# A change to a kernel

A Trainium2 kernel in raw Bass. Each change is traced through the code before it is run; then its result is given, and at the end why.

## The inputs

From the reference program:

~~~python
kernel_name = 'mk_sandwich_d1_jaxref_r8_2dea79'
~~~

The reference program's inputs, by name, type and shape:

~~~text
L0_attn_x: float32 [8, 256, 128]
L0_attn_Wk: float32 [128, 128]
L0_attn_bk: float32 [128]
L0_attn_Wq: float32 [128, 128]
L0_attn_bq: float32 [128]
L0_attn_Wv: float32 [128, 128]
L0_attn_bv: float32 [128]
L0_attn_Wlr: float32 [128, 1]
L0_attn_blr: float32 [1]
L0_attn_W1: float32 [128, 128]
L0_attn_b1: float32 [128]
L0_attn_W2: float32 [128, 128]
L0_attn_b2: float32 [128]
L0_ffn_ln_g: float32 [128]
L0_ffn_ln_b: float32 [128]
L0_ffn_rW: float32 [128, 8]
L0_ffn_rb: float32 [8]
L0_ffn_W1: float32 [8, 128, 256]
L0_ffn_b1: float32 [8, 256]
L0_ffn_W2: float32 [8, 256, 128]
L0_ffn_b2: float32 [8, 128]
~~~

## The kernel

This version passes the check below. Parts that the changes do not touch are left out, as marked.

~~~python
from contextlib import ExitStack
import concourse.bass as bass
from concourse import mybir
ALU = mybir.AluOpType
ACT = mybir.ActivationFunctionType
AX_X = mybir.AxisListType.X
F32 = mybir.dt.float32
F32R = mybir.dt.float32r
ENG = mybir.EngineType
P = 128
BLOCK = 512
LN_EPS = 1e-5
LR = 0.01
WD = 0.01
MAX_ALR = 0.1
ADAM_EPS = 1e-8
def widths(D, E, HF):
    packs = []
    for names in ((("Wk", D), ("Wv", D), ("W1", D), ("Wlr", D), ("blr", 1), ("vectors", 7 + E * HF // D)),
                  (("W2", D), ("W2T", D), ("Wq", D), ("rW", E), ("rb", E), ("b2", D))):
        pack, first = {}, 0
        for name, width in names:
            pack[name] = (first, width)
            first += width
        packs.append((pack, first))
    return packs
def memory_and_experts(nc, x, early, late, fW1, fW2, out):
    B, S, D = x.shape
    E, H, HF = fW1.shape
    N = B * S
    T = N // P
    NB = N // BLOCK
    TB = BLOCK // P
    C = HF // P
    assert D == P and H == P and T == NB * TB
    UNITS = NB * E * C
    UB = E * C
    PIECES = 4
    GRAD_SCALE = 2.0 * MAX_ALR / D
    x_v = x.rearrange("b s d -> (b s) d").rearrange("(p t) d -> p t d", p=P)
    out_v = out.rearrange("b s d -> (b s) d").rearrange("(p t) d -> p t d", p=P)
    with ExitStack() as ctx:
        def sb(name, shape, dt=F32):
            return ctx.enter_context(nc.sbuf_tensor(name, shape, dt))
        def sem(name):
            return ctx.enter_context(nc.semaphore(name))
        bank = [ctx.enter_context(nc.psum_tensor(f"bank{i}", [P, BLOCK], F32)) for i in range(8)]
# ... lines 48 to 83 left out
        RING, SPLIT_RING = 6, 5
# ... lines 85 to 89 left out
        lo_buf = [sb(f"lo_buf{i}", [P, BLOCK], F32R) for i in range(SPLIT_RING)]
        ident = sb("ident", [P, P])
        (early_at, early_width), (late_at, late_width) = widths(D, E, HF)
        early_sb = sb("early_sb", [P, early_width])
        late_sb = sb("late_sb", [P, late_width])
        def part(pack, at, name):
            first, width = at[name]
            return pack[:, first:first + width]
        wk_sb, wv_sb, w1_sb, wlr_b, blr_b, cols = (part(early_sb, early_at, n) for n in early_at)
        w2_sb, w2T_sb, wq_sb, rw_sb, rb_b, b2_stack = (part(late_sb, late_at, n) for n in late_at)
        BK, BQ, BV, B1, B2, G, BB, FB1 = range(8)
        w1n, w2n = sb("w1n", [P, P]), sb("w2n", [P, P])
        adam_tmp = sb("adam_tmp", [P, 2, P])
        gb = sb("gb", [P, 2, NB])
        gbs = sb("gbs", [P, 2])
        gb_tmp = sb("gb_tmp", [P, 2])
        bn = sb("bn", [P, 2])
        b2_hi = sb("b2_hi", [P, H], F32R)
        b2_lo = sb("b2_lo", [P, H], F32R)
# ... lines 109 to 114 left out
        minus_half = sb("minus_half", [P, TB])
        ramp = sb("ramp", [P, TB, E])
        lg, ex, pr, eq, oh1, oh2 = (kT[:, i * T * E:(i + 1) * T * E].rearrange("p (t e) -> p t e", e=E)
                                    for i in range(6))
        w_hi = sb("w_hi", [P, T, E], F32R)
        red = kT[:, 6 * T * E:7 * T * E].rearrange("p (i t) -> p i t", t=T)
        x_in = [sem(f"x_in{i}") for i in range(NB)]
        early_in, late_in, fw1_in, fw2_in = (sem(n) for n in ("early_in", "late_in", "fw1_in", "fw2_in"))
        out_done = sem("out_done")
        zeroed, ident_ready, half_ready, table_ready, ramp_ready, wpad_zero = (sem(n) for n in (
            "zeroed", "ident_ready", "half_ready", "table_ready", "ramp_ready", "wpad_zero"))
        sel_ready, fw_hi_done, fw_lo_done, b2hi_done, b2lo_done = (sem(n) for n in (
            "sel_ready", "fw_hi_done", "fw_lo_done", "b2hi_done", "b2lo_done"))
        dve_step = sem("dve_step")
        vpe_ready = [sem(f"vpe_ready{i}") for i in range(5)]
        rstd_ready = [sem(f"rstd_ready{i}") for i in range(5)]
        xn_ready, k_mm, kT_ready, v_mm, vT_ready, z1_mm, sig1_ready = (sem(n) for n in (
            "xn_ready", "k_mm", "kT_ready", "v_mm", "vT_ready", "z1_mm", "sig1_ready"))
        s1_done, h1_done, hv_done, alr_mm, alr_ready, z2_mm, sig2_ready, s2_done = (sem(n) for n in (
            "s1_done", "h1_done", "hv_done", "alr_mm", "alr_ready", "z2_mm", "sig2_ready", "s2_done"))
        e_done, u2_done, d2_done, dz2_done, dh1_mm, dh1_done, u1_done, d1_done, dz1_done = (
            sem(n) for n in ("e_done", "u2_done", "d2_done", "dz2_done", "dh1_mm", "dh1_done",
                             "u1_done", "d1_done", "dz1_done"))
        tr_mm, tr_out, q_mm, qT_ready, gw2_mm, gw1_mm, w2n_ready, w1n_ready, bn_ready = (
            sem(n) for n in ("tr_mm", "tr_out", "q_mm", "qT_ready", "gw2_mm", "gw1_mm",
                             "w2n_ready", "w1n_ready", "bn_ready"))
        rz1_mm, rsig1_ready, rh1_done, rz2_mm, rsig2_ready, r_done, r_tr = (sem(n) for n in (
            "rz1_mm", "rsig1_ready", "rh1_done", "rz2_mm", "rsig2_ready", "r_done", "r_tr"))
        x1_ready, zt_ready, zt_tr, zT_ready, zhi_done, zlo_done = (
            sem(n) for n in ("x1_ready", "zt_ready", "zt_tr",
                             "zT_ready", "zhi_done", "zlo_done"))
        lg_mm, lg_shift, ex_ready, w_ready, w_tr, wT_ready = (sem(n) for n in (
            "lg_mm", "lg_shift", "ex_ready", "w_ready", "w_tr", "wT_ready"))
        rs1_done, rs2_done, shift_ready, lg_read, dp_done = (sem(n) for n in (
            "rs1_done", "rs2_done", "shift_ready", "lg_read", "dp_done"))
        h_mm, g_done, wb_mm, t_done, hi_done, lo_done, y_mm = (sem(n) for n in (
            "h_mm", "g_done", "wb_mm", "t_done", "hi_done", "lo_done", "y_mm"))
        oT_ready, o_tr, y_ready, yn_done = (sem(n) for n in (
            "oT_ready", "o_tr", "y_ready", "yn_done"))
        TURNS = [("x", 0), ("x", 1), ("x", 2)]
        for w in range(NB + 1):
            TURNS += [turn for turn in (("dz2", w - 1), ("k", w), ("h1", w), ("dz1", w - 1), ("x", w + 3))
                      if 0 <= turn[1] < NB]
        def turn(kind, b):
            return TURNS.index((kind, b))
        WARM_UP = 24
        Y_TR, Y_STATS, Y_NORM = 1, 2, 5
        ROUTER, ROUTER_STEPS, EXP, EXP_PIECES, W_TR = 0, 3, 1, 6, 11
        R_TR, NORM_R, RESIDUAL, NORM_Z, Z_TR, Z_LOW = 3, 5, 8, 11, 13, 14
        RZ1, RZ2 = (0, 1, 2, 0), (3, 5, 6, 1)
        R_BANK = (4, 5, 4, 4)
        H_AHEAD, WB_AHEAD, T_AHEAD, HI_AHEAD, LO_AHEAD = 5, 4, 3, 3, 2
        def tiles(b):
            return range(TB * b, TB * b + TB)
        def cut(tensor, b):
            return tensor[:, b * BLOCK:(b + 1) * BLOCK]
        def tok(tensor, b):
            return tensor[:, TB * b:TB * b + TB, :]
        def col(i):
            return cols[:, i:i + 1]
        def bank3(i):
            return bank[i][:].rearrange("p (t d) -> p t d", d=P)
        block = ctx.enter_context(nc.Block())
        @block.sync
        def _(sp):
            def load_x(b):
                sp.dma_start(tok(x_tok, b), tok(x_v, b)).then_inc(x_in[b], 16)
            load_x(0)
            sp.dma_start(early_sb[:], early).then_inc(early_in, 16)
            load_x(1)
            load_x(2)
            sp.dma_start(late_sb[:], late).then_inc(late_in, 16)
            load_x(3)
            sp.dma_start(fW_raw[:].rearrange("p (e f) -> p e f", f=HF),
                         fW1.rearrange("e h f -> h e f")).then_inc(fw1_in, 16)
            sp.wait_ge(fw_lo_done, PIECES)
            sp.dma_start(fW_raw[:].rearrange("p (e h) -> p e h", h=H),
                         fW2.rearrange("e (c f) h -> f (e c) h", f=P)).then_inc(fw2_in, 16)
            for b in range(NB):
                sp.wait_ge(yn_done, b + 1)
                sp.dma_start(tok(out_v, b), tok(x1_tok, b)).then_inc(out_done, 16)
            sp.wait_ge(out_done, 16 * NB)
        @block.gpsimd
        def _(pool):
            pool.memset(ident[:], 0.0).then_inc(zeroed, 1)
            pool.wait_ge(zeroed, 1)
            pool.affine_select(out=ident[:], in_=ident[:], compare_op=ALU.not_equal, fill=1.0, base=0,
                               pattern=[[-1, P]], channel_multiplier=1).then_inc(ident_ready, 1)
            pool.memset(minus_half[:], -0.5).then_inc(half_ready, 1)
            pool.wait_ge(half_ready, 1)
            def rsqrt(ln, b):
                pool.wait_ge(vpe_ready[ln], b + 1)
                pool.tensor_tensor(rstd[:, ln, TB * b:TB * b + TB], vpe[:, ln, TB * b:TB * b + TB],
                                   minus_half[:], ALU.pow).then_inc(rstd_ready[ln], 1)
            rsqrt(LX, 0)
            rsqrt(LX, 1)
# ... lines 211 to 214 left out
            def split_weights(layer, piece, loaded, hi, lo):
                if piece == 0:
                    pool.wait_ge(loaded, 16)
                s = slice(piece * E * HF // PIECES, (piece + 1) * E * HF // PIECES)
                pool.tensor_scalar(hi[:, s], fW_raw[:, s], 1.0, 0.0, ALU.mult, ALU.add).then_inc(fw_hi_done, 1)
                pool.wait_ge(fw_hi_done, layer * PIECES + piece + 1)
                pool.tensor_tensor(lo[:, s], fW_raw[:, s], hi[:, s].bitcast(F32),
                                   ALU.subtract).then_inc(fw_lo_done, 1)
# ... lines 223 to 236 left out
            pool.wait_ge(ident_ready, 1)
            pool.tensor_tensor(sel[:], ident[:, 0:E], ident[:, E:2 * E], ALU.add).then_inc(sel_ready, 1)
            pool.wait_ge(late_in, 16)
            pool.tensor_scalar(b2_hi[:], b2_stack, 1.0, 0.0, ALU.mult, ALU.add).then_inc(b2hi_done, 1)
# ... lines 241 to 243 left out
            def clear_w(b):
                pool.wait_ge(rh1_done, b + 1)
                pool.memset(w_pad[:, TB * b:TB * b + TB, :], 0.0).then_inc(wpad_zero, 1)
# ... lines 247 to 256 left out
            def lo(n):
                pool.wait_ge(hi_done, n + 1)
                pool.tensor_tensor(lo_buf[n % SPLIT_RING][:], t_buf[n % RING], hi_buf[n % SPLIT_RING][:].bitcast(F32),
                                   ALU.subtract).then_inc(lo_done, 1)
# ... lines 261 to 277 left out
        def _(pe):
            def mm(out_, lhsT, rhs, start=True, stop=True):
                return pe.matmul(out_, lhsT, rhs, start=start, stop=stop)
            def transposed(kind, b, pieces):
                n = turn(kind, b)
                if n:
                    pe.wait_ge(tr_out, n)
                for i in range(TB):
                    last = pe.transpose(bank[7][:, i * P:(i + 1) * P], pieces(i), ident[:])
                last.then_inc(tr_mm, 1)
            def feature_major_x(b):
                pe.wait_ge(xn_ready, b + 1)
                transposed("x", b, lambda i: xn_tok[:, TB * b + i, :])
            def token_major(kind, source, b, ready):
                pe.wait_ge(ready, b + 1)
                transposed(kind, b, lambda i: source[:, b * BLOCK + i * P:b * BLOCK + (i + 1) * P])
            def k_product(b):
                pe.wait_ge(tr_out, turn("x", b) + 1)
                if b:
                    pe.wait_ge(kT_ready, b)
                mm(bank[1][:], wk_sb, cut(xnT, b)).then_inc(k_mm, 1)
            def q_product(b):
                pe.wait_ge(late_in, 16)
                if b:
                    pe.wait_ge(qT_ready, b)
                else:
                    pe.wait_ge(kT_ready, NB)
                mm(bank[1][:], wq_sb, cut(xnT, b)).then_inc(q_mm, 1)
            def v_product(b):
                if b:
                    pe.wait_ge(alr_ready, b)
                mm(bank[2][:], wv_sb, cut(xnT, b)).then_inc(v_mm, 1)
            def alr_product(b):
                pe.wait_ge(vT_ready, b + 1)
                mm(bank[2][:], wlr_b, cut(xnT, b)).then_inc(alr_mm, 1)
            def z1_product(b):
                pe.wait_ge(kT_ready, b + 1)
                if b:
                    pe.wait_ge(sig1_ready, b)
                    pe.wait_ge(s1_done, b)
                mm(bank[3][:], w1_sb, cut(kT, b)).then_inc(z1_mm, 1)
            def z2_product(b):
                pe.wait_ge(h1_done, b + 1)
                if b == 0:
                    pe.wait_ge(late_in, 16)
                else:
                    pe.wait_ge(sig2_ready, b)
                    pe.wait_ge(s2_done, b)
                mm(bank[5][:], w2_sb, cut(h1T, b)).then_inc(z2_mm, 1)
            def dh1_product(b):
                pe.wait_ge(dz2_done, b + 1)
                if b:
                    pe.wait_ge(dh1_done, b)
                mm(bank[6][:], w2T_sb, cut(dz2T, b)).then_inc(dh1_mm, 1)
            def gradient(into, left, right, b, kind, done):
                pe.wait_ge(tr_out, turn(kind, b) + 1)
                for t in tiles(b):
                    last = mm(into, left[:, t, :], right[:, t, :], start=(t == 0), stop=(t == T - 1))
                if b == NB - 1:
                    last.then_inc(done, 1)
            def keep_clock(count):
                for _ in range(count):
                    pe.transpose(bank[6][:, 0:P], ident[:], ident[:])
            pe.wait_ge(ident_ready, 1)
            keep_clock(WARM_UP)
            feature_major_x(0)
            pe.wait_ge(early_in, 16)
            k_product(0)
            feature_major_x(1)
            v_product(0)
            z1_product(0)
            k_product(1)
            alr_product(0)
            feature_major_x(2)
            for w in range(NB + 1):
                if w:
                    dh1_product(w - 1)
                    token_major("dz2", dz2T, w - 1, dz2_done)
                if w < NB:
                    z2_product(w)
                if w + 1 < NB:
                    v_product(w + 1)
                if w < NB:
                    token_major("k", kT, w, kT_ready)
                if w == NB:
                    q_product(w - 1)
                if w:
                    gradient(bank[0][:, 0:P], h1_tok, dz2_tok, w - 1, "dz2", gw2_mm)
                if w + 1 < NB:
                    z1_product(w + 1)
                if w < NB:
                    token_major("h1", h1T, w, h1_done)
                if w + 1 < NB:
                    alr_product(w + 1)
                if w:
                    token_major("dz1", dz1T, w - 1, dz1_done)
                if w + 2 < NB:
                    k_product(w + 2)
                if w + 3 < NB:
                    feature_major_x(w + 3)
                if 0 < w < NB:
                    q_product(w - 1)
                if w:
                    gradient(bank[4][:, 0:P], k_tok, dz1_tok, w - 1, "dz1", gw1_mm)
            def rz1_product(b):
                if b == 0:
                    pe.wait_ge(w1n_ready, 1)
                    pe.wait_ge(qT_ready, NB)
                if b == NB - 1:
                    pe.wait_ge(rs1_done, 1)
                mm(bank[RZ1[b]][:], w1n[:], cut(qT, b)).then_inc(rz1_mm, 1)
            def rz2_product(b):
                pe.wait_ge(rh1_done, b + 1)
                if b == 0:
                    pe.wait_ge(w2n_ready, 1)
                    pe.wait_ge(dh1_done, NB)
                if b == NB - 1:
                    pe.wait_ge(rs1_done, 2)
                mm(bank[RZ2[b]][:], w2n[:], cut(r_h1T, b)).then_inc(rz2_mm, 1)
            def r_transpose(b):
                pe.wait_ge(r_done, b + 1)
                if b == 1:
                    pe.wait_ge(rs2_done, 2)
                if b >= 2:
                    pe.wait_ge(lg_read, b)
                for i in range(TB):
                    last = pe.transpose(bank[R_BANK[b]][:, i * P:(i + 1) * P],
                                        rT[:, b * BLOCK + i * P:b * BLOCK + (i + 1) * P], ident[:])
                last.then_inc(r_tr, 1)
            def z_transpose(b):
                pe.wait_ge(zt_ready, b + 1)
                if b:
                    pe.wait_ge(zhi_done, b)
                else:
                    pe.wait_ge(dh1_done, NB)
                for i, t in enumerate(tiles(b)):
                    last = pe.transpose(bank[7][:, i * P:(i + 1) * P], zt_tok[:, t, :], ident[:])
                last.then_inc(zt_tr, 1)
            def logits(b):
                pe.wait_ge(zT_ready, b + 1)
                pe.wait_ge(x1_ready, b + 1)
                if b == 1:
                    pe.wait_ge(lg_read, 1)
                for i, t in enumerate(tiles(b)):
                    last = mm(bank[4][:, i * E:(i + 1) * E], zT[:, t * P:(t + 1) * P], rw_sb)
                last.then_inc(lg_mm, 1)
            def w_transpose(b):
                pe.wait_ge(w_ready, b + 1)
                if b == 0:
                    pe.wait_ge(x1_ready, 2)
                if b >= 2:
                    pe.wait_ge(y_ready, b - 1)
                elif b:
                    pe.wait_ge(wT_ready, b)
                for i, t in enumerate(tiles(b)):
                    last = pe.transpose(bank[5][:, i * P:(i + 1) * P], w_pad[:, t, :], ident[:])
                last.then_inc(w_tr, 1)
            rz1_product(0)
            rz1_product(1)
            rz2_product(0)
            rz1_product(2)
            r_transpose(0)
            rz2_product(1)
            rz1_product(3)
            rz2_product(2)
            rz2_product(3)
            r_transpose(1)
            z_transpose(0)
            logits(0)
            def product3(into, w_hi, w_lo, a_hi, a_lo, start, stop):
                mm(into, w_hi, a_hi, start=start, stop=False)
                mm(into, w_lo, a_hi, start=False, stop=False)
                return mm(into, w_hi, a_lo, start=False, stop=stop)
            def weights(n):
                j, i = divmod(n, UB)
                e = i // C
                pe.wait_ge(wT_ready, j + 1)
                if n >= 2 * C:
                    pe.wait_ge(t_done, n - C)
                mm(bank[2 + e % 2][:], sel[:, e:e + 1].to_broadcast([P, P]), cut(wT, j)).then_inc(wb_mm, 1)
            def hidden(n):
                j, i = divmod(n, UB)
                s = slice(i * P, (i + 1) * P)
                if i == 0:
                    pe.wait_ge(zhi_done, j + 1)
                    pe.wait_ge(zlo_done, j + 1)
                if n >= 2:
                    pe.wait_ge(g_done, n - 1)
                product3(bank[n % 2][:], fW1_hi[:, s], fW1_lo[:, s], cut(z_hi, j), cut(z_lo, j),
                         True, True).then_inc(h_mm, 1)
            def output(n):
                i = n % UB
                s = slice(i * H, (i + 1) * H)
                pe.wait_ge(lo_done, n + 1)
                product3(bank[6][:], fW2_hi[:, s], fW2_lo[:, s], hi_buf[n % SPLIT_RING][:], lo_buf[n % SPLIT_RING][:],
                         False, i == UB - 1).then_inc(y_mm, 1)
            def bias_term(j):
                if j:
                    pe.wait_ge(oT_ready, j)
                mm(bank[6][:], b2_hi[:], cut(wT, j), start=True, stop=False)
                mm(bank[6][:], b2_lo[:], cut(wT, j), start=False, stop=False)
            def final_transpose(b):
                pe.wait_ge(oT_ready, b + 1)
                pe.wait_ge(wT_ready, min(b + 2, NB))
                if b == NB - 1:
                    pe.wait_ge(y_ready, b)
                for i in range(TB):
                    last = pe.transpose(bank[5][:, i * P:(i + 1) * P],
                                        oT[:, b * BLOCK + i * P:b * BLOCK + (i + 1) * P], ident[:])
                last.then_inc(o_tr, 1)
            pe.wait_ge(fw_lo_done, 2 * PIECES)
            pe.wait_ge(rs1_done, NB)
            pe.wait_ge(rs2_done, NB)
            for n in range(4):
                hidden(n)
            w_transpose(0)
            pe.wait_ge(sel_ready, 1)
            pe.wait_ge(b2lo_done, 1)
            weights(0)
            weights(C)
            z_transpose(1)
            hidden(4)
            bias_term(0)
            logits(1)
            for j in range(NB):
                for i in range(UB):
                    n = j * UB + i
                    if n + H_AHEAD < UNITS:
                        hidden(n + H_AHEAD)
                    if n + WB_AHEAD < UNITS and (n + WB_AHEAD) % C == 0:
                        weights(n + WB_AHEAD)
                    if i == 0 and j:
                        bias_term(j)
                    output(n)
                    if i == Y_TR and j:
                        final_transpose(j - 1)
                    if i == R_TR and j + 2 < NB:
                        r_transpose(j + 2)
                    if i == Z_TR and j + 2 < NB:
                        z_transpose(j + 2)
                    if i == W_TR and j + 1 < NB:
                        w_transpose(j + 1)
                    if i == Z_TR + 1 and j + 2 < NB:
                        logits(j + 2)
            final_transpose(NB - 1)
        @block.scalar
        def _(act):
            def copy(dst, src, s, **kw):
                act.activation(dst, src, ACT.Identity, **kw).then_inc(s, 1)
            def sigmoid(b, product, source, into, bias, s):
                act.wait_ge(product, b + 1)
                act.activation(cut(into, b), source[:], ACT.Sigmoid, bias=bias).then_inc(s, 1)
            def transposed(kind, b, into):
                n = turn(kind, b)
                act.wait_ge(tr_mm, n + 1)
                act.activation(into, bank3(7), ACT.Identity).then_inc(tr_out, 1)
            def xnT_out(b):
                transposed("x", b, cut(xnT, b).rearrange("p (t d) -> p t d", d=P))
            def kT_out(b):
                act.wait_ge(k_mm, b + 1)
                copy(cut(kT, b), bank[1][:], kT_ready, bias=col(BK))
            def sig1_out(b):
                sigmoid(b, z1_mm, bank[3], sig1, col(B1), sig1_ready)
            def vT_out(b):
                act.wait_ge(v_mm, b + 1)
                copy(cut(vT, b), bank[2][:], vT_ready, bias=col(BV))
            def qT_out(b):
                act.wait_ge(q_mm, b + 1)
                copy(cut(qT, b), bank[1][:], qT_ready, bias=col(BQ))
            def alr_out(b):
                sigmoid(b, alr_mm, bank[2], alrT, blr_b, alr_ready)
            act.wait_ge(half_ready, 1)
            act.activation(gb_tmp[:, 0:1], minus_half[:, 0:1], ACT.Sigmoid).then_inc(table_ready, 1)
            xnT_out(0)
            act.wait_ge(early_in, 16)
            kT_out(0)
            xnT_out(1)
            vT_out(0)
            sig1_out(0)
            kT_out(1)
            alr_out(0)
            xnT_out(2)
            for w in range(NB + 1):
                if w:
                    transposed("dz2", w - 1, tok(dz2_tok, w - 1))
                if w < NB:
                    sigmoid(w, z2_mm, bank[5], sig2, col(B2), sig2_ready)
                if w + 1 < NB:
                    vT_out(w + 1)
                if w < NB:
                    transposed("k", w, tok(k_tok, w))
                if w == NB:
                    qT_out(w - 1)
                if w + 1 < NB:
                    sig1_out(w + 1)
                if w < NB:
                    transposed("h1", w, tok(h1_tok, w))
                if w + 1 < NB:
                    alr_out(w + 1)
                if w:
                    transposed("dz1", w - 1, tok(dz1_tok, w - 1))
                if w + 2 < NB:
                    kT_out(w + 2)
                if w + 3 < NB:
                    xnT_out(w + 3)
                if 0 < w < NB:
                    qT_out(w - 1)
            def rsig1_out(b):
                if b == 0:
                    act.wait_ge(bn_ready, 1)
                    act.wait_ge(dz1_done, NB)
                sigmoid(b, rz1_mm, bank[RZ1[b]], r_sig1, bn[:, 0:1], rsig1_ready)
            def rsig2_out(b):
                sigmoid(b, rz2_mm, bank[RZ2[b]], r_sig2, bn[:, 1:2], rsig2_ready)
            def zT_out(b):
                act.wait_ge(zt_tr, b + 1)
                copy(cut(zT, b), bank[7][:], zT_ready, scale=col(G), bias=col(BB))
                copy(cut(z_hi, b), bank[7][:], zhi_done, scale=col(G), bias=col(BB))
            def exponentials(b):
                act.wait_ge(lg_shift, b + 1)
                act.activation(tok(ex, b), tok(lg, b), ACT.Exp).then_inc(ex_ready, 1)
            def wT_out(b):
                act.wait_ge(w_tr, b + 1)
                copy(cut(wT, b), bank[5][:], wT_ready)
            rsig1_out(0)
            rsig1_out(1)
            rsig2_out(0)
            rsig1_out(2)
            rsig2_out(1)
            rsig1_out(3)
            rsig2_out(2)
            rsig2_out(3)
            zT_out(0)
            exponentials(0)
            def gelu(n):
                act.wait_ge(h_mm, n + 1)
                if n >= RING:
                    act.wait_ge(t_done, n - RING + 1)
                act.activation(g_buf[n % RING], bank[n % 2][:], ACT.Gelu,
                               bias=col(FB1 + n % UB)).then_inc(g_done, 1)
            def hi(n):
                act.wait_ge(t_done, n + 1)
                if n >= SPLIT_RING:
                    act.wait_ge(y_mm, n - SPLIT_RING + 1)
                copy(hi_buf[n % SPLIT_RING][:], t_buf[n % RING], hi_done)
            for n in range(4):
                gelu(n)
            wT_out(0)
            hi(0)
            zT_out(1)
            hi(1)
            gelu(4)
            hi(2)
# ... lines 631 to 646 left out
        def _(dve):
            steps = [0]
            def link(ins):
                steps[0] += 1
                count = steps[0]
                ins.then_inc(dve_step, 1)
                yield
                dve.wait_ge(dve_step, count)
            def run(*pieces):
                pieces = list(pieces)
                while pieces:
                    pieces = [p for p in pieces if next(p, "end") != "end"]
            def advance(pieces, count):
                for _ in range(count):
                    next(pieces, None)
            def span(b):
                return slice(TB * b, TB * b + TB)
            def statistics(ln, b, source):
                for i, t in enumerate(tiles(b)):
                    last = dve.bn_stats(stats[:, t, :], source(i, t))
                yield from link(last)
                for t in tiles(b):
                    last = dve.bn_aggr(mv[:, ln, t, :], stats[:, t, :])
                yield from link(last)
            def plus_eps(ln, b):
                dve.tensor_scalar(vpe[:, ln, span(b)], mv[:, ln, span(b), 1], LN_EPS, None,
                                  ALU.add).then_inc(vpe_ready[ln], 1)
            def normalise(ln, b, into, source, scale):
                for t in tiles(b):
                    last = dve.tensor_scalar(into[:, t, :], source[:, t, :], mv[:, ln, t, 0:1],
                                             scale[:, t:t + 1], ALU.subtract, ALU.mult)
                return last
            def x_stats(b):
                dve.wait_ge(x_in[b], 16)
                run(statistics(LX, b, lambda i, t: x_tok[:, t, :]))
                plus_eps(LX, b)
            def x_norm(b):
                dve.wait_ge(rstd_ready[LX], b + 1)
                normalise(LX, b, xn_tok, x_tok, rstd[:, LX, :]).then_inc(xn_ready, 1)
            def layer1(b):
                dve.wait_ge(sig1_ready, b + 1)
                dve.scalar_tensor_tensor(out=cut(s1, b), in0=bank[3][:], scalar=col(B1),
                                         in1=cut(sig1, b), op0=ALU.add, op1=ALU.mult).then_inc(s1_done, 1)
                dve.wait_ge(s1_done, b + 1)
                dve.tensor_tensor(cut(h1T, b), cut(s1, b), cut(kT, b), ALU.add).then_inc(h1_done, 1)
            def layer1_slope(b):
                dve.scalar_tensor_tensor(out=cut(u1T, b), in0=cut(s1, b), scalar=1.0, in1=cut(sig1, b),
                                         op0=ALU.subtract, op1=ALU.mult).then_inc(u1_done, 1)
            def layer2(b):
# ... lines 696 to 705 left out
                dve.scalar_tensor_tensor(out=cut(dpT, b), in0=cut(hvT, b), scalar=GRAD_SCALE,
                                         in1=cut(alrT, b), op0=ALU.mult, op1=ALU.mult).then_inc(dp_done, 1)
                dve.wait_ge(dp_done, b + 1)
                dve.wait_ge(d2_done, b + 1)
                dve.scalar_tensor_tensor(out=cut(dz2T, b), in0=cut(dpT, b), scalar=1.0, in1=cut(d2T, b),
                                         op0=ALU.mult, op1=ALU.mult,
                                         accum_out=gb[:, 1, b:b + 1]).then_inc(dz2_done, 1)
            def layer1_back(b):
                dve.wait_ge(dh1_mm, b + 1)
                dve.tensor_tensor(cut(dh1T, b), bank[6][:], cut(dpT, b), ALU.add).then_inc(dh1_done, 1)
                dve.wait_ge(dh1_done, b + 1)
                dve.wait_ge(d1_done, b + 1)
                dve.scalar_tensor_tensor(out=cut(dz1T, b), in0=cut(dh1T, b), scalar=1.0, in1=cut(d1T, b),
                                         op0=ALU.mult, op1=ALU.mult,
                                         accum_out=gb[:, 0, b:b + 1]).then_inc(dz1_done, 1)
            def adam(new, old, g, tmp, rcp, ready):
                yield from link(dve.tensor_scalar(tmp, g, -1.0, ADAM_EPS, ALU.mult, ALU.add))
                yield from link(dve.scalar_tensor_tensor(out=tmp, in0=g, scalar=ADAM_EPS, in1=tmp, op0=ALU.add,
                                              op1=ALU.max))
                yield from link(dve.reciprocal(rcp, tmp))
                yield from link(dve.scalar_tensor_tensor(out=tmp, in0=g, scalar=-LR, in1=rcp, op0=ALU.mult, op1=ALU.mult))
                last = dve.scalar_tensor_tensor(out=new, in0=old, scalar=1.0 - LR * WD, in1=tmp,
                                                op0=ALU.mult, op1=ALU.add)
                last.then_inc(ready, 1)
            x_stats(0)
            x_stats(1)
            x_norm(0)
            x_stats(2)
            x_norm(1)
            x_stats(3)
            x_norm(2)
            dve.wait_ge(early_in, 16)
            x_norm(3)
            for w in range(NB + 1):
                if w < NB:
                    layer1(w)
                if w:
                    layer1_back(w - 1)
                if w < NB:
                    layer1_slope(w)
                    layer2(w)
            dve.wait_ge(late_in, 16)
            dve.wait_ge(gw2_mm, 1)
            run(adam(w2n[:], w2_sb, bank[0][:, 0:P], adam_tmp[:, 0, :], adam_tmp[:, 1, :], w2n_ready))
            dve.wait_ge(dz1_done, NB)
            run(link(dve.tensor_reduce(gbs[:], gb[:], AX_X, ALU.add)))
            run(adam(bn[:], cols[:, B1:B1 + 2], gbs[:], gb_tmp[:], gb[:, 0, 0:2], bn_ready))
            dve.wait_ge(w2n_ready, 1)
            dve.wait_ge(gw1_mm, 1)
            run(adam(w1n[:], w1_sb, bank[4][:, 0:P], adam_tmp[:, 0, :], adam_tmp[:, 1, :], w1n_ready))
            dve.wait_ge(bn_ready, 1)
            def retrieve1(b):
                dve.wait_ge(rsig1_ready, b + 1)
                dve.scalar_tensor_tensor(out=cut(r_sig1, b), in0=bank[RZ1[b]][:], scalar=bn[:, 0:1],
                                         in1=cut(r_sig1, b), op0=ALU.add, op1=ALU.mult).then_inc(rs1_done, 1)
                dve.wait_ge(rs1_done, b + 1)
                dve.wait_ge(qT_ready, b + 1)
                dve.tensor_tensor(cut(r_h1T, b), cut(r_sig1, b), cut(qT, b), ALU.add).then_inc(rh1_done, 1)
            def retrieve2(b):
                dve.wait_ge(rsig2_ready, b + 1)
                dve.scalar_tensor_tensor(out=cut(r_sig2, b), in0=bank[RZ2[b]][:], scalar=bn[:, 1:2],
                                         in1=cut(r_sig2, b), op0=ALU.add, op1=ALU.mult).then_inc(rs2_done, 1)
                dve.wait_ge(rs2_done, b + 1)
                dve.tensor_tensor(cut(rT, b), cut(r_sig2, b), cut(r_h1T, b), ALU.add).then_inc(r_done, 1)
            def norm_r(b):
                dve.wait_ge(r_tr, b + 1)
                yield from statistics(LR_, b, lambda i, t: bank[R_BANK[b]][:, i * P:(i + 1) * P])
                plus_eps(LR_, b)
            def residual(b):
                dve.wait_ge(rstd_ready[LR_], b + 1)
                for i, t in enumerate(tiles(b)):
                    last = dve.scalar_tensor_tensor(out=x1_tok[:, t, :], in0=bank[R_BANK[b]][:, i * P:(i + 1) * P],
                                                    scalar=rstd[:, LR_, t:t + 1], in1=x_tok[:, t, :],
                                                    op0=ALU.mult, op1=ALU.add)
                last.then_inc(x1_ready, 1)
                dve.tensor_tensor(shift[:, 0, span(b)], mv[:, LR_, span(b), 0], rstd[:, LR_, span(b)],
                                  ALU.mult).then_inc(shift_ready, 1)
                yield
                dve.wait_ge(x1_ready, b + 1)
                yield from statistics(L1, b, lambda i, t: x1_tok[:, t, :])
                dve.tensor_scalar(vpe[:, LZ, span(b)], mv[:, L1, span(b), 1], 1.0 + LN_EPS, LN_EPS * LN_EPS,
                                  ALU.mult, ALU.add).then_inc(vpe_ready[LZ], 1)
                plus_eps(L1, b)
            def norm_z(b):
                dve.wait_ge(rstd_ready[LZ], b + 1)
                normalise(L1, b, zt_tok, x1_tok, rstd[:, LZ, :]).then_inc(zt_ready, 1)
            def z_low(b):
                dve.wait_ge(zhi_done, b + 1)
                dve.tensor_tensor(cut(z_lo, b), cut(zT, b), cut(z_hi, b).bitcast(F32),
                                  ALU.subtract).then_inc(zlo_done, 1)
            def wide(v):
                return v.unsqueeze(2).to_broadcast([P, TB, E])
            def small(i, b):
                return red[:, i, span(b)]
            MX, SM, RS, M1, F1, M2, F2, DN = range(8)
            def first_largest(b, source, most, rank, onehot):
                yield from link(dve.tensor_reduce(small(most, b), source, AX_X, ALU.max))
                yield from link(dve.tensor_tensor(tok(eq, b), source, wide(small(most, b)), ALU.is_equal))
                yield from link(dve.tensor_tensor(tok(eq, b), tok(eq, b), ramp[:], ALU.mult))
                yield from link(dve.tensor_reduce(small(rank, b), tok(eq, b), AX_X, ALU.max))
                yield from link(dve.tensor_tensor(tok(onehot, b), tok(eq, b), wide(small(rank, b)),
                                                  ALU.is_equal))
            def router(b):
                if b == 0:
                    dve.wait_ge(ramp_ready, 1)
                dve.wait_ge(lg_mm, b + 1)
                dve.tensor_tensor(tok(lg, b), bank[4][:, 0:TB * E].rearrange("p (t e) -> p t e", e=E),
                                  rb_b.unsqueeze(1).to_broadcast([P, TB, E]), ALU.add).then_inc(lg_read, 1)
                yield
                dve.wait_ge(lg_read, b + 1)
                yield from link(dve.tensor_reduce(small(MX, b), tok(lg, b), AX_X, ALU.max))
                dve.tensor_tensor(tok(lg, b), tok(lg, b), wide(small(MX, b)),
                                  ALU.subtract).then_inc(lg_shift, 1)
                for _ in range(EXP_PIECES if b else 1):
                    yield
                dve.wait_ge(ex_ready, b + 1)
                yield from link(dve.tensor_reduce(small(SM, b), tok(ex, b), AX_X, ALU.add))
                yield from link(dve.reciprocal(small(RS, b), small(SM, b)))
                yield from link(dve.tensor_tensor(tok(pr, b), tok(ex, b), wide(small(RS, b)), ALU.mult))
                yield from first_largest(b, tok(pr, b), M1, F1, oh1)
                yield from link(dve.scalar_tensor_tensor(out=tok(ex, b), in0=tok(oh1, b), scalar=-2.0,
                                                         in1=tok(pr, b), op0=ALU.mult, op1=ALU.add))
                yield from first_largest(b, tok(ex, b), M2, F2, oh2)
                dve.tensor_tensor(tok(oh1, b), tok(oh1, b), tok(oh2, b), ALU.add)
                yield from link(dve.tensor_tensor(small(DN, b), small(M1, b), small(M2, b), ALU.add))
                dve.tensor_tensor(tok(oh1, b), tok(oh1, b), tok(pr, b), ALU.mult)
                yield from link(dve.tensor_scalar(small(DN, b), small(DN, b), 1e-8, None, ALU.max))
                yield from link(dve.reciprocal(small(RS, b), small(DN, b)))
                yield from link(dve.tensor_tensor(tok(pr, b), tok(oh1, b), wide(small(RS, b)), ALU.mult))
                yield from link(dve.tensor_copy(tok(w_hi, b), tok(pr, b)))
                dve.wait_ge(wpad_zero, b + 1)
                dve.tensor_copy(w_pad[:, TB * b:TB * b + TB, 0:E], tok(w_hi, b).bitcast(F32))
                dve.tensor_tensor(w_pad[:, TB * b:TB * b + TB, E:2 * E], tok(pr, b),
                                  tok(w_hi, b).bitcast(F32), ALU.subtract).then_inc(w_ready, 1)
            def weigh(n):
                dve.wait_ge(g_done, n + 1)
                if n % C == 0:
                    dve.wait_ge(wb_mm, n // C + 1)
                if n >= RING:
                    dve.wait_ge(lo_done, n - RING + 1)
                dve.tensor_tensor(t_buf[n % RING], g_buf[n % RING], bank[2 + n // C % 2][:],
                                  ALU.mult).then_inc(t_done, 1)
            def y_stats(b):
                dve.wait_ge(o_tr, b + 1)
                dve.wait_ge(rstd_ready[L1], b + 1)
                for i, t in enumerate(tiles(b)):
                    last = dve.scalar_tensor_tensor(out=y_tok[:, t, :], in0=x1_tok[:, t, :],
                                                    scalar=rstd[:, L1, t:t + 1],
                                                    in1=bank[5][:, i * P:(i + 1) * P],
                                                    op0=ALU.mult, op1=ALU.add)
                last.then_inc(y_ready, 1)
                yield
                dve.wait_ge(y_ready, b + 1)
                yield from statistics(LY, b, lambda i, t: y_tok[:, t, :])
                plus_eps(LY, b)
            def y_norm(b):
                dve.wait_ge(rstd_ready[LY], b + 1)
                dve.wait_ge(shift_ready, b + 1)
                yield from link(dve.scalar_tensor_tensor(out=shift[:, 1, span(b)], in0=mv[:, LY, span(b), 0],
                                                         scalar=-1.0, in1=rstd[:, LY, span(b)],
                                                         op0=ALU.mult, op1=ALU.mult))
                yield from link(dve.tensor_tensor(shift[:, 1, span(b)], shift[:, 1, span(b)],
                                                  shift[:, 0, span(b)], ALU.subtract))
                for t in tiles(b):
                    last = dve.tensor_scalar(y_tok[:, t, :], y_tok[:, t, :], rstd[:, LY, t:t + 1],
                                             shift[:, 1, t:t + 1], ALU.mult, ALU.add)
                yield from link(last)
                dve.tensor_tensor(tok(x1_tok, b), tok(x1_tok, b), tok(y_tok, b), ALU.add).then_inc(yn_done, 1)
            retrieve1(0)
            retrieve1(1)
            retrieve2(0)
            retrieve1(2)
            run(norm_r(0))
            retrieve1(3)
            run(residual(0))
            retrieve2(1)
            norm_z(0)
            retrieve2(2)
            retrieve2(3)
            run(norm_r(1))
            z_low(0)
            run(router(0), residual(1))
            norm_z(1)
            for n in range(T_AHEAD):
                weigh(n)
                if n == 1:
                    z_low(1)
            for j in range(NB):
                result_stats, result = y_stats(j - 1), y_norm(j - 1)
                routing = router(j + 1)
                r_stats, x1 = norm_r(j + 2), residual(j + 2)
                for i in range(UB):
                    n = j * UB + i
                    if n + T_AHEAD < UNITS:
                        weigh(n + T_AHEAD)
                    if j:
                        if i >= Y_STATS:
                            advance(result_stats, 2)
                        if i >= Y_NORM:
                            advance(result, 2)
                    if j + 1 < NB and i >= ROUTER:
                        advance(routing, ROUTER_STEPS if i < W_TR - 1 else UB * UB)
                    if j + 2 < NB:
                        if i >= NORM_R:
                            advance(r_stats, 2)
                        if i >= RESIDUAL:
                            advance(x1, 2)
                        if i == NORM_Z:
                            norm_z(j + 2)
                        if i == Z_LOW:
                            z_low(j + 2)
            run(y_stats(NB - 1))
            run(y_norm(NB - 1))
_OUTS = [((8, 256, 128), 'float32')]
def kernel(**inputs):
    import numpy as _np
    import concourse.bacc as _bacc
    from concourse import mybir as _mybir
    from concourse.bass_utils import run_bass_kernel_spmd as _run
    a = {name[3:]: _np.asarray(value) for name, value in inputs.items()}
    E, D, HF = a["ffn_W1"].shape
    vectors = [a[f"attn_{n}"] for n in ("bk", "bq", "bv", "b1", "b2")] + [a["ffn_ln_g"], a["ffn_ln_b"]]
    parts = {
        "Wk": a["attn_Wk"], "Wv": a["attn_Wv"], "W1": a["attn_W1"],
        "Wlr": _np.broadcast_to(a["attn_Wlr"], (D, D)), "blr": _np.broadcast_to(a["attn_blr"], (D, 1)),
        "vectors": _np.stack(vectors + list(a["ffn_b1"].reshape(-1, D)), axis=1),
        "W2": a["attn_W2"], "W2T": a["attn_W2"].T, "Wq": a["attn_Wq"], "rW": a["ffn_rW"],
        "rb": _np.broadcast_to(a["ffn_rb"], (D, E)),
# ... lines 934 to 938 left out
    for name, value in (("x", a["attn_x"]), ("early", early), ("late", late), ("fW1", a["ffn_W1"]),
# ... lines 940 to 942 left out
        args.append(nc.dram_tensor(f"in_{name}_dram", value.shape, _mybir.dt.from_np(value.dtype),
                                   kind="ExternalInput").ap())
    for i, (shape, dtype) in enumerate(_OUTS):
        dt = _mybir.dt.from_np(_np.dtype(dtype))
        args.append(nc.dram_tensor(f"out_{i}_dram", shape, dt, kind="ExternalOutput").ap())
# ... lines 948 to 951 left out
~~~

## The check

Each version is built for the chip and then run in the instruction-level simulator with its race detector on. The run must end, and the outputs must be finite and agree with the reference within bounds. A version can fail by a data race, a semaphore race, a deadlock, NaN or inf, wrong values, a read of memory that it has not written, or a refusal by the build. The simulator fills memory that was never written with NaN and refuses most reads of bytes that still belong to an earlier tile.

## Change 1, to the kernel above

~~~diff
--- before.py
+++ after.py
@@ -158,10 +158,11 @@
         def turn(kind, b):
             return TURNS.index((kind, b))
         WARM_UP = 24
+        KEEP = (2, 4, 4, 12, 4, 6, 6, 8)
         Y_TR, Y_STATS, Y_NORM = 1, 2, 5
         ROUTER, ROUTER_STEPS, EXP, EXP_PIECES, W_TR = 0, 3, 1, 6, 11
         R_TR, NORM_R, RESIDUAL, NORM_Z, Z_TR, Z_LOW = 3, 5, 8, 11, 13, 14
-        RZ1, RZ2 = (0, 1, 2, 0), (3, 5, 6, 1)
+        RZ1, RZ2 = (0, 1, 2, 0), (3, 5, 6, 2)
         R_BANK = (4, 5, 4, 4)
         H_AHEAD, WB_AHEAD, T_AHEAD, HI_AHEAD, LO_AHEAD = 5, 4, 3, 3, 2
         def tiles(b):
@@ -335,11 +336,11 @@
                     last = mm(into, left[:, t, :], right[:, t, :], start=(t == 0), stop=(t == T - 1))
                 if b == NB - 1:
                     last.then_inc(done, 1)
-            def keep_clock(count):
+            def keep_clock(scratch, count):
                 for _ in range(count):
-                    pe.transpose(bank[6][:, 0:P], ident[:], ident[:])
+                    pe.transpose(bank[scratch][:, 0:P], ident[:], ident[:])
             pe.wait_ge(ident_ready, 1)
-            keep_clock(WARM_UP)
+            keep_clock(6, WARM_UP)
             feature_major_x(0)
             pe.wait_ge(early_in, 16)
             k_product(0)
@@ -360,7 +361,7 @@
                 if w < NB:
                     token_major("k", kT, w, kT_ready)
                 if w == NB:
-                    q_product(w - 1)
+                    q_product(1)
                 if w:
                     gradient(bank[0][:, 0:P], h1_tok, dz2_tok, w - 1, "dz2", gw2_mm)
                 if w + 1 < NB:
@@ -375,14 +376,17 @@
                     k_product(w + 2)
                 if w + 3 < NB:
                     feature_major_x(w + 3)
-                if 0 < w < NB:
-                    q_product(w - 1)
+                if w == NB - 1:
+                    q_product(0)
                 if w:
                     gradient(bank[4][:, 0:P], k_tok, dz1_tok, w - 1, "dz1", gw1_mm)
+            for b in range(2, NB):
+                q_product(b)
+            keep_clock(7, KEEP[0])
             def rz1_product(b):
                 if b == 0:
                     pe.wait_ge(w1n_ready, 1)
-                    pe.wait_ge(qT_ready, NB)
+                pe.wait_ge(qT_ready, b + 1)
                 if b == NB - 1:
                     pe.wait_ge(rs1_done, 1)
                 mm(bank[RZ1[b]][:], w1n[:], cut(qT, b)).then_inc(rz1_mm, 1)
@@ -392,7 +396,7 @@
                     pe.wait_ge(w2n_ready, 1)
                     pe.wait_ge(dh1_done, NB)
                 if b == NB - 1:
-                    pe.wait_ge(rs1_done, 2)
+                    pe.wait_ge(rs1_done, 3)
                 mm(bank[RZ2[b]][:], w2n[:], cut(r_h1T, b)).then_inc(rz2_mm, 1)
             def r_transpose(b):
                 pe.wait_ge(r_done, b + 1)
@@ -434,15 +438,20 @@
                 last.then_inc(w_tr, 1)
             rz1_product(0)
             rz1_product(1)
+            keep_clock(7, KEEP[1])
             rz2_product(0)
             rz1_product(2)
+            keep_clock(7, KEEP[2])
             r_transpose(0)
             rz2_product(1)
             rz1_product(3)
             rz2_product(2)
             rz2_product(3)
+            keep_clock(7, KEEP[3])
+            z_transpose(0)
+            pe.wait_ge(rs2_done, 3)
+            keep_clock(6, KEEP[4])
             r_transpose(1)
-            z_transpose(0)
             logits(0)
             def product3(into, w_hi, w_lo, a_hi, a_lo, start, stop):
                 mm(into, w_hi, a_hi, start=start, stop=False)
@@ -487,12 +496,15 @@
                 last.then_inc(o_tr, 1)
             pe.wait_ge(fw_lo_done, 2 * PIECES)
             pe.wait_ge(rs1_done, NB)
-            pe.wait_ge(rs2_done, NB)
             for n in range(4):
                 hidden(n)
+                keep_clock(6, KEEP[5])
+            keep_clock(6, KEEP[6])
             w_transpose(0)
+            keep_clock(6, KEEP[7])
             pe.wait_ge(sel_ready, 1)
             pe.wait_ge(b2lo_done, 1)
+            pe.wait_ge(rs2_done, NB)
             weights(0)
             weights(C)
             z_transpose(1)
@@ -567,7 +579,7 @@
                 if w < NB:
                     transposed("k", w, tok(k_tok, w))
                 if w == NB:
-                    qT_out(w - 1)
+                    qT_out(1)
                 if w + 1 < NB:
                     sig1_out(w + 1)
                 if w < NB:
@@ -580,8 +592,10 @@
                     kT_out(w + 2)
                 if w + 3 < NB:
                     xnT_out(w + 3)
-                if 0 < w < NB:
-                    qT_out(w - 1)
+                if w == NB - 1:
+                    qT_out(0)
+            for b in range(2, NB):
+                qT_out(b)
             def rsig1_out(b):
                 if b == 0:
                     act.wait_ge(bn_ready, 1)
@@ -749,10 +763,10 @@
             run(adam(w2n[:], w2_sb, bank[0][:, 0:P], adam_tmp[:, 0, :], adam_tmp[:, 1, :], w2n_ready))
             dve.wait_ge(dz1_done, NB)
             run(link(dve.tensor_reduce(gbs[:], gb[:], AX_X, ALU.add)))
-            run(adam(bn[:], cols[:, B1:B1 + 2], gbs[:], gb_tmp[:], gb[:, 0, 0:2], bn_ready))
             dve.wait_ge(w2n_ready, 1)
             dve.wait_ge(gw1_mm, 1)
-            run(adam(w1n[:], w1_sb, bank[4][:, 0:P], adam_tmp[:, 0, :], adam_tmp[:, 1, :], w1n_ready))
+            run(adam(w1n[:], w1_sb, bank[4][:, 0:P], adam_tmp[:, 0, :], adam_tmp[:, 1, :], w1n_ready),
+                adam(bn[:], cols[:, B1:B1 + 2], gbs[:], gb_tmp[:], gb[:, 0, 0:2], bn_ready))
             dve.wait_ge(bn_ready, 1)
             def retrieve1(b):
                 dve.wait_ge(rsig1_ready, b + 1)
@@ -881,9 +895,9 @@
             retrieve2(1)
             norm_z(0)
             retrieve2(2)
-            retrieve2(3)
             run(norm_r(1))
             z_low(0)
+            retrieve2(3)
             run(router(0), residual(1))
             norm_z(1)
             for n in range(T_AHEAD):
~~~

### Trace

1. Hunks in order.
- Constants: `KEEP` is added, and `RZ2[3]` goes from bank 1 to bank 2.
- `keep_clock` takes a scratch bank; the warm-up still names bank 6.
- PE loop: `q_product(0)` moves to w=3 and `q_product(1)` to w=4. Blocks 2 and 3 come after the loop, followed by 2 transposes into bank 7. Touches bank 1, `q_mm`, `qT_ready`.
- `rz1_product`: the wait `qT_ready >= NB` at b=0 becomes `qT_ready >= b + 1` for each b. Banks 0, 1, 2, 0.
- `rz2_product(3)`: `rs1_done` 2 becomes 3.
- PE retrieval sequence: fillers into banks 7 and 6, `z_transpose(0)` before `r_transpose(1)`, and a new wait `rs2_done >= 3`.
- Before the expert loop: the wait `rs2_done >= NB` moves below `w_transpose(0)`, with fillers in bank 6.
- ACT: the `qT_out` order follows PE.
- DVE: the bn adam runs interleaved with the w1n adam, and `retrieve2(3)` comes after `z_low(0)`.

2. Sizes: N = 8*256 = 2048, so T=16, NB=4, TB=4.

3. Do PE and ACT agree on the q order? PE at w=3 issues dz2(2), k(3), h1(3), dz1(2), then q(0). ACT at w=3 drains the same turns, then runs `qT_out(0)`. At w=4 PE issues dz2(3), q(1), dz1(3), then q(2), q(3); ACT runs dz2(3), qT(1), dz1(3), qT(2), qT(3). The counts q_mm 1..4 and qT_ready 1..4 rise in block order. `q_product(0)` waits `kT_ready >= 4`, and `kT_out(3)` is at w=1 on ACT, before. No cycle here.

4. Bank 1 among the q products: q(b) waits `qT_ready >= b`, so q(3) writes after `qT_out(2)` has read. The last reader of bank 1 from this phase is `copy(cut(qT, b), bank[1][:], qT_ready, ...)` with b=3, whose completion makes qT_ready 4.

5. Which instruction writes bank 1 next? Fillers go to bank 7. `rz1_product(0)` waits w1n_ready 1 and qT_ready 1, and writes bank 0. `rz1_product(1)` waits `qT_ready >= 2` and does `mm(bank[RZ1[b]][:], w1n[:], cut(qT, b))` with RZ1[1] = 1, so it writes all of bank 1. The removed wait, `qT_ready >= NB` at b=0, had also covered that bank. Is anything left that orders `qT_out(3)` before this write?

6. Candidates. The PE's own earlier wait in `q_product(3)` is qT_ready 3, which covers only `qT_out(2)`. The w1n_ready wait comes from DVE's adam, whose waits are w2n_ready, dz1_done 4 and gw1_mm 1. gw1_mm is incremented by the last matmul of `gradient(bank[4]...)` at w=4, issued before q(2) and q(3). DVE waits on no qT_ready until `retrieve1`. So w1n_ready can come while q(2), q(3) and their copies are in flight.

7. Could the other direction help through ACT? `rsig1_out(0)` follows `qT_out(3)` on ACT, but it waits for rz1_mm and gives rsig1_ready; PE waits for nothing from it before `rz1_product(1)`. `rs1_done` is first waited on by PE at `rz1_product(3)`. Between q(3) and `rz1_product(1)` stand only two fillers and `rz1_product(0)`.

8. Timing as a check: after gw1_mm, PE does q(2), ACT copies 512 columns, PE does q(3), ACT copies 512 columns again. DVE meanwhile does about ten small linked operations, now interleaved with bn. Both chains are of a similar length, so overlap is possible, and no semaphore closes it. The Trainium skill's PSUM page says that a TensorE write and a ScalarE access in one bank and quadrant at once is a collision that the hardware does not arbitrate. It is an unordered write against a read, and wrong q values for block 3 would also be possible.

9. Remaining places. Fillers in bank 7: the last ACT read there is turn dz1(3), and `gradient(..., "dz1", ...)` at w=4 waits `tr_out >= turn + 1`. The next bank 7 reader, `zT_out(0)`, follows zt_tr, raised by the last PE transpose after all bank 7 fillers; the Trainium skill's TensorE page has matmuls complete in program order. Closed.

10. Bank 2 for rz2(3): its occupant rz1(2) is read by `rsig1_out(2)` and `retrieve1(2)`; rs1_done 3 covers both, the first through rsig1_ready. `weights(0)` rewrites bank 2 after `rs2_done >= NB`, still ahead of it. `hidden(0)` and `hidden(1)` use banks 0 and 1, last read by `retrieve1(3)` and `retrieve1(1)`, covered by `rs1_done >= NB`. Losing the rs2 wait there is safe since rz2(3) left bank 1.

11. Bank 6 fillers: rz2(2) sits in bank 6; its readers end at rs2_done 3, which is waited on just before. `bias_term(0)` restarts the bank with start=True. `w_transpose(0)` uses bank 5 after `x1_ready >= 2`.

12. Deadlock? `rs2_done >= 3` needs `retrieve2(2)`, which DVE runs after `norm_z(0)` and before `norm_r(1)`. The latter needs `r_transpose(1)`, now after that wait. `z_low(0)` needs `zT_out(0)`, which follows `rsig2_out(3)`; rz2(3) is issued before `z_transpose(0)`. `retrieve2(3)` precedes `router(0)`. No cycle.

13. Interleaved adams: w1n uses adam_tmp, bn uses gbs, gb_tmp and gb[:, 0, 0:2]. No bytes are shared, each chain waits for its own dve_step count, and adam_tmp is free after w2n_ready. gbs was waited for by the earlier `run(link(...))`. Sound.

14. Lines 48 to 83 are left out, so aliasing of qT, r_sig1 and others there is not judged.

15. Weighing: the only fault found is the bank 1 write of `rz1_product(1)` against the read by `qT_out(3)`. It is present in the ordering graph on every schedule, since qT_ready 2 or 3 does not imply 4. Everything else closes. A detector that looks at orderings should report it at that matmul, before any output is compared; only one that needs actual overlap in time might miss it. The forecast is a data race on PSUM bank 1.

Verdict before the run: it fails with a data race (chance of passing: 12 in 100).

### Result

The version failed with a data race.

~~~text
PsumBankConflict: PSUM bank conflict (core 0): Activation READ(bank1) and the earlier PE WRITE(bank1) both use PSUM bank 1, partitions 0-31, and nothing orders them: the earlier instruction is PE instruction #168 and engine Activation is only synchronized with PE instructions through #164.
Prior Instruction I-587 :  PE Matmult wait:S[qT_ready]>=2 out=[dt.float32@bank1_set:[[512, 128], [1, 512]]] in=[dt.float32@qT_set+512:[[2048, 128], [1, 512]], dt.float32@w1n_set:[[128, 128], [1, 128]]] start_tensor_calc=True stop_tensor_calc=True tile_size=(128, 128) tile_position=(0, 0)  update:S[rz1_mm]++1
Current Instruction I-1508 : ACT Activation wait:S[q_mm]>=4 out=[dt.float32@qT_set+1536:[[2048, 128], [1, 512]]] in=[dt.float32@bank1_set:[[512, 128], [1, 512]], dt.float32@early_sb_set+514:[[536, 128], [1, 1]], 1, 0] func=ActivationFunctionType.Identity  update:S[qT_ready]++1
~~~

## Trying a fix

Steps 5 to 7 already found this fault: PE #168, I-587, is `rz1_product(1)` with `qT_ready` 2; Activation I-1508, `q_mm` 4, is `qT_out(3)`, synchronized only through #164. The bank 1 write needs all four qT copies counted.

~~~diff
--- before.py
+++ after.py
@@ -387,5 +387,5 @@
                 if b == 0:
                     pe.wait_ge(w1n_ready, 1)
-                pe.wait_ge(qT_ready, b + 1)
+                pe.wait_ge(qT_ready, NB if b else 1)
                 if b == NB - 1:
                     pe.wait_ge(rs1_done, 1)
~~~

`rz1_product(1)` now waits for `qT_ready` 4, raised by the last bank 1 read, while block 0 in bank 0 still starts after one copy. ACT needs nothing from retrieval before `qT_out(3)`, so no cycle arises. The remaining risk is buffer sharing in the left-out lines: `hidden(0)` and its gelu no longer wait for `rs2_done` NB, and `z_low(0)` precedes `retrieve2(3)`. A second race there would have been hidden, but passing is likelier. Chance of passing: 80 in 100.

The patched version passed the check.

The pass confirms the cause; the patched version was not run on a chip. The wait cures the fault, giving up the overlap of `rz1_product(1)` with `qT_out(3)`. The forecast's "still starts after one copy" is false: `q_product(3)`, earlier in PE order, already waits for three, so block 0 skips only the fourth. Buffer sharing in left-out lines was a guess; the passing check reported none. No hunk was tested alone.

## Why change 1 failed

The deciding rule, from the message, is that two engines' accesses to one PSUM bank and quadrant (here bank 1, partitions 0-31) need an ordering. Before the change, the wait for all `NB` copies ahead of the first retrieval matmul gave it between the `qT_out` reads of bank 1 and every later write to that bank. The PSUM page of the Trainium skill says such accesses at once collide without arbitration, so on a chip the run can end with an error and wrong data (not run).

The trace in hindsight. Steps 5 to 7 decided it: bank 1, a count of 2 or 3 against the needed 4, and no other path to PE.

Step 15 is false in "should report it at that matmul": the report came at the Activation, with the matmul as the earlier instruction.

Step 8's "similar length" is a guess. The result settles only that the simulator took the write before the read in this run.

The patched version keeps the filler, `RZ2`, reordering and adam edits closed in steps 9 to 13. Step 14 left aliasing open because lines are not printed; the pass raises no objection there.

To carry over. When a wait for all of a producer's blocks is relaxed to one block, check what else the full count protected, in particular a PSUM bank that the matmul overwrites while another engine still has later blocks to read from it.
